# Combine stage: interleaving the first batch's expert-output split with the first group's softmax work on the Vector, Scalar and Tensor engines

A Trainium2 kernel in raw Bass, reviewed for correctness before it was run.

## The reference

~~~python
import numpy as np
import jax
import jax.numpy as jnp
def _softmax(x, axis=-1):
    return jax.nn.softmax(x, axis=axis)
def _gelu(x):
    return jax.nn.gelu(x, approximate=True)
def _silu(x):
    return jax.nn.silu(x)
def _sigmoid(x):
    return jax.nn.sigmoid(x)
def _layernorm(x, axis=-1, eps=1e-05):
    m = jnp.mean(x, axis=axis, keepdims=True)
    v = jnp.var(x, axis=axis, keepdims=True)
    return (x - m) / jnp.sqrt(v + eps)
def _scatter_add(tgt, idx, src, axis=0):
    return tgt.at[idx].add(src)
def _segment_sum(src, seg, n):
    return jax.ops.segment_sum(src, seg, n)
kernel_name = 'mk_macaron_d1_jaxref_r4_5ff95c'
def setup_inputs(seed: int=0):
    np.random.seed(seed)
    _w = jnp.asarray
    def _L0_attn_setup():
        import jax, jax.numpy as jnp
        import numpy as np
        CHUNK = 32
        key = jax.random.key(seed)
        ks = jax.random.split(key, 7)
        B, T, D = (4, 2048, 256)
        s = 1.0 / np.sqrt(D)
        return {'x': jax.random.normal(ks[0], (B, T, D), jnp.float32), 'W_q': jax.random.normal(ks[1], (D, D), jnp.float32) * s, 'W_k': jax.random.normal(ks[2], (D, D), jnp.float32) * s, 'W_v': jax.random.normal(ks[3], (D, D), jnp.float32) * s, 'W_g': jax.random.normal(ks[4], (D, D), jnp.float32) * s, 'W_o': jax.random.normal(ks[5], (D, D), jnp.float32) * s, 'log_decay': jax.random.normal(ks[6], (D,), jnp.float32) * 0.1}
    _L0_attn_in = _L0_attn_setup()
    def _L0_ffn_setup():
        import jax, jax.numpy as jnp
        import numpy as np
        B, N, D = (4, 1024, 256)
        E, S, F = (16, 64, 512)
        DO = 256
        EPS = 1e-05
        def _layernorm(x, g, b):
            mu = jnp.mean(x, axis=-1, keepdims=True)
            var = jnp.mean(jnp.square(x - mu), axis=-1, keepdims=True)
            return (x - mu) * jax.lax.rsqrt(var + EPS) * g + b
        key = jax.random.key(seed)
        ks = jax.random.split(key, 8)
        d = {'x': jax.random.normal(ks[0], (B, N, D), dtype=jnp.float32), 'norm_g': jnp.ones((D,), jnp.float32), 'norm_b': jnp.zeros((D,), jnp.float32), 'slot_g': jnp.ones((D,), jnp.float32), 'slot_b': jnp.zeros((D,), jnp.float32), 'scale': jnp.ones((1,), jnp.float32), 'slot_embeds': jax.random.normal(ks[1], (E, S, D), jnp.float32) / np.sqrt(D), 'Wg': jax.random.normal(ks[2], (E, D, F), jnp.float32) * np.sqrt(2.0 / (D + F)), 'bg': jnp.zeros((E, F), jnp.float32), 'Wu': jax.random.normal(ks[3], (E, D, F), jnp.float32) * np.sqrt(2.0 / (D + F)), 'bu': jnp.zeros((E, F), jnp.float32), 'Wd': jax.random.normal(ks[4], (E, F, DO), jnp.float32) * np.sqrt(2.0 / (F + DO)), 'bd': jnp.zeros((E, DO), jnp.float32)}
        return d
    _L0_ffn_in = _L0_ffn_setup()
    _d = {'L0_attn_x': _L0_attn_in['x'], 'L0_attn_W_q': _L0_attn_in['W_q'], 'L0_attn_W_k': _L0_attn_in['W_k'], 'L0_attn_W_v': _L0_attn_in['W_v'], 'L0_attn_W_g': _L0_attn_in['W_g'], 'L0_attn_W_o': _L0_attn_in['W_o'], 'L0_attn_log_decay': _L0_attn_in['log_decay'], 'L0_ffn_norm_g': _L0_ffn_in['norm_g'], 'L0_ffn_norm_b': _L0_ffn_in['norm_b'], 'L0_ffn_slot_g': _L0_ffn_in['slot_g'], 'L0_ffn_slot_b': _L0_ffn_in['slot_b'], 'L0_ffn_scale': _L0_ffn_in['scale'], 'L0_ffn_slot_embeds': _L0_ffn_in['slot_embeds'], 'L0_ffn_Wg': _L0_ffn_in['Wg'], 'L0_ffn_bg': _L0_ffn_in['bg'], 'L0_ffn_Wu': _L0_ffn_in['Wu'], 'L0_ffn_bu': _L0_ffn_in['bu'], 'L0_ffn_Wd': _L0_ffn_in['Wd'], 'L0_ffn_bd': _L0_ffn_in['bd']}
    _x0 = _d['L0_attn_x']
    _d['L0_attn_x'] = jax.random.normal(jax.random.fold_in(jax.random.key(seed), 1), (4, 2048, 256), dtype=_x0.dtype)
    del _x0
    return _d
def reference(L0_attn_x, L0_attn_W_q, L0_attn_W_k, L0_attn_W_v, L0_attn_W_g, L0_attn_W_o, L0_attn_log_decay, L0_ffn_norm_g, L0_ffn_norm_b, L0_ffn_slot_g, L0_ffn_slot_b, L0_ffn_scale, L0_ffn_slot_embeds, L0_ffn_Wg, L0_ffn_bg, L0_ffn_Wu, L0_ffn_bu, L0_ffn_Wd, L0_ffn_bd):
    def _L0_attn_ref(x, W_q, W_k, W_v, W_g, W_o, log_decay):
        import jax, jax.numpy as jnp
        import numpy as np
        CHUNK = 32
        B, T, D = x.shape
        C = CHUNK
        nc = T // C
        Q = x @ W_q.T
        K = x @ W_k.T
        V = x @ W_v.T
        decay = jax.lax.stop_gradient(jax.nn.sigmoid(log_decay[0]))
        pos = jnp.arange(C, dtype=x.dtype)
        diff = pos[:, None] - pos[None, :]
        mask = jnp.where(diff >= 0, decay ** diff, jnp.zeros((), x.dtype))
        Qc = Q.reshape(B, nc, C, D)
        Kc = K.reshape(B, nc, C, D)
        Vc = V.reshape(B, nc, C, D)
        S = jnp.einsum('bncd,bnkd->bnck', Qc, Kc) * mask
        O = jnp.einsum('bnck,bnkd->bncd', S, Vc).reshape(B, T, D)
        gate = jax.nn.sigmoid(x @ W_g.T)
        out = gate * O @ W_o.T + x
        return out
    def _L0_ffn_ref(x, norm_g, norm_b, slot_g, slot_b, scale, slot_embeds, Wg, bg, Wu, bu, Wd, bd):
        import jax, jax.numpy as jnp
        import numpy as np
        B, N, D = (4, 1024, 256)
        E, S, F = (16, 64, 512)
        DO = 256
        EPS = 1e-05
        def _layernorm(x, g, b):
            mu = jnp.mean(x, axis=-1, keepdims=True)
            var = jnp.mean(jnp.square(x - mu), axis=-1, keepdims=True)
            return (x - mu) * jax.lax.rsqrt(var + EPS) * g + b
        x = _layernorm(x, norm_g, norm_b)
        se = _layernorm(slot_embeds, slot_g, slot_b) * scale
        logits = jnp.einsum('bnd,esd->bnes', x, se)
        dispatch = jax.nn.softmax(logits, axis=1)
        combine = jax.nn.softmax(logits.reshape(x.shape[0], x.shape[1], -1), axis=-1)
        slots = jnp.einsum('bnd,bnes->besd', x, dispatch)
        gate = jax.nn.gelu(jnp.einsum('besd,edf->besf', slots, Wg) + bg[None, :, None, :], approximate=False)
        up = jnp.einsum('besd,edf->besf', slots, Wu) + bu[None, :, None, :]
        eout = jnp.einsum('besf,efo->beso', gate * up, Wd) + bd[None, :, None, :]
        eout = eout.reshape(eout.shape[0], -1, eout.shape[-1])
        return jnp.einsum('bns,bso->bno', combine, eout)
    x = L0_attn_x
    x = x + 0.5 * _L0_ffn_ref(_layernorm(x, axis=-1), L0_ffn_norm_g, L0_ffn_norm_b, L0_ffn_slot_g, L0_ffn_slot_b, L0_ffn_scale, L0_ffn_slot_embeds, L0_ffn_Wg, L0_ffn_bg, L0_ffn_Wu, L0_ffn_bu, L0_ffn_Wd, L0_ffn_bd)
    x = x + _L0_attn_ref(_layernorm(x, axis=-1), L0_attn_W_q, L0_attn_W_k, L0_attn_W_v, L0_attn_W_g, L0_attn_W_o, L0_attn_log_decay)
    x = x + 0.5 * _L0_ffn_ref(_layernorm(x, axis=-1), L0_ffn_norm_g, L0_ffn_norm_b, L0_ffn_slot_g, L0_ffn_slot_b, L0_ffn_scale, L0_ffn_slot_embeds, L0_ffn_Wg, L0_ffn_bg, L0_ffn_Wu, L0_ffn_bu, L0_ffn_Wd, L0_ffn_bd)
    return x
_drawn_inputs = setup_inputs
def setup_inputs(seed=0):
    import zlib
    import numpy as np
    out = dict(_drawn_inputs(seed))
    spreads = {'L0_ffn_norm_g': (1.0, 0.2),
     'L0_ffn_norm_b': (0.0, 0.1),
     'L0_ffn_slot_g': (1.0, 0.2),
     'L0_ffn_slot_b': (0.0, 0.1),
     'L0_ffn_bg': (0.0, 0.1),
     'L0_ffn_bu': (0.0, 0.1),
     'L0_ffn_bd': (0.0, 0.1)}
    factors = {}
    for name, (base, spread) in spreads.items():
        noise = np.random.default_rng([zlib.crc32(name.encode()), seed]).standard_normal(out[name].shape)
        drawn = base * np.exp(spread * noise) if base else spread * noise
        out[name] = jnp.asarray(drawn.astype(out[name].dtype))
    for name, factor in factors.items():
        out[name] = (out[name] * factor).astype(out[name].dtype)
    return out
~~~

## The kernel before

This version passed the check below.

Parts that the change does not touch are left out, as marked.

~~~python
from contextlib import ExitStack
import concourse.bass as bass
from concourse import mybir
F32 = mybir.dt.float32
F32R = mybir.dt.float32r
ALU = mybir.AluOpType
ACT = mybir.ActivationFunctionType
AX_X = mybir.AxisListType.X
P = 128
B, T, D = 4, 2048, 256
E, S, F = 16, 64, 512
CHUNK = 32
EPS = 1e-5
KD = D // P
KF = F // P
SL = E * S
NSC = SL // P
GT = 4
GN = GT * P
NG = T // GN
BANK = 512
HB = SL // BANK
DMA = 16
class Scope:
# ... lines 25 to 27 left out
    def sb(self, name, shape, dt=F32):
        return self.ctx.enter_context(self.nc.sbuf_tensor(self.tag + name, shape, dt))
    def ps(self, name, shape):
        return self.ctx.enter_context(self.nc.psum_tensor(self.tag + name, shape, F32))
    def sem(self, name):
        self.sems.append(self.nc.alloc_semaphore(self.tag + name))
# ... lines 34 to 46 left out
def setup_stage(nc, c, prm):
    with ExitStack() as ctx:
# ... lines 49 to 62 left out
        LOADS = 8 + 2 * KD
# ... lines 64 to 66 left out
        def _(sp):
# ... lines 68 to 73 left out
            sp.dma_start(norm_b[:, :], row(prm["norm_b"])).then_inc(loads, DMA)
            for name, v in (("gain", "norm_g"), ("shift", "norm_b")):
                for k in range(KD):
                    sp.dma_start(c[name][:, k:k + 1], prm[v][k * P:(k + 1) * P].rearrange("(p a) -> p a", a=1))\
# ... lines 78 to 152 left out
def route_stage(nc, c, tag, x_in, slots, neg_row_max, logits_dram, xn_dram):
    with ExitStack() as ctx:
# ... lines 155 to 189 left out
        LAST = B * NG - 1
        HALF = NSC // 2
# ... lines 192 to 395 left out
        def _(act):
# ... lines 397 to 413 left out
            def emit(b, fill, drain):
                for g in range(NG):
# ... lines 416 to 468 left out
                    if drain and g == NG - 1:
                        for k in range(KD):
                            for h in range(HB):
                                act.wait_ge(scaled, 1 + KD * HB * (b - 1) + HB * k + h + 1)
                                half = slots[:, k, h * (E // HB):(h + 1) * (E // HB), b - 1, :]
                                act.activation(half, half, ACT.Identity, bias=c["shift"][:, k:k + 1],
                                               scale=c["gain"][:, k:k + 1]).then_inc(slots_done, 1)
            batches(act, emit)
        @block.tensor
        def _(pe):
# ... lines 479 to 529 left out
            def emit(b, fill, drain):
                for g in range(NG):
# ... lines 532 to 565 left out
                    for t in range(GT):
                        if drain:
                            pe.wait_ge(e_lo_done, 1 + HB * (GT * j + t + 1))
                            if t < GT - 1:
                                transpose_exp(j, g, t + 1, fill)
                            elif g == NG - 1:
                                pe.wait_ge(diag_done, b)
                                for h in range(HB):
                                    pe.matmul(ps_t[h][:, :], c["ones"][:, :],
                                              diag[:, h * (BANK // P):(h + 1) * (BANK // P), :],
                                              start=True, stop=True).then_inc(inv_mm, 1)
                            elif not fill:
                                pe.wait_ge(exp_done, NSC * (j + 2))
                                transpose_exp(j + 1, g + 1, 0, False)
# ... lines 580 to 589 left out
def expert_stage(nc, c, tag, prm, slots, eout, neg_row_max, max_rows_dram):
    with ExitStack() as ctx:
# ... lines 592 to 599 left out
        R = B * S
# ... lines 601 to 753 left out
                        pe.wait_ge(hidden_out, KF * (e - 1) + f + 1)
                    cols = slice(f * P, (f + 1) * P)
                    for i, n in enumerate("gu"):
                        out = ps_h[f][:, i * R:(i + 1) * R]
                        for k in range(KD):
                            pe.matmul(out, hi[n][q][:, k, cols], in_hi[q][:, k, :], start=k == 0, stop=False)
                            pe.matmul(out, hi[n][q][:, k, cols], in_lo[q][:, k, :], start=False, stop=False)
                            mm = pe.matmul(out, lo[n][q][:, k, cols], in_hi[q][:, k, :], start=False, stop=k == KD - 1)
                    mm.then_inc(hidden_mm, 1)
            def down(e, q, first):
                pe.wait_ge(h_lo_done, e + 1)
                pe.wait_ge(down_lo, e + 1)
                if not first:
                    pe.wait_ge(eout_done, 1 + B * (e - 1))
                for r in range(R // P):
                    out, rows = ps_o[q][:, r * D:(r + 1) * D], slice(r * P, (r + 1) * P)
                    for f in range(KF):
                        pe.matmul(out, h_hi[q][:, f, rows], hi["d"][q][:, f, :], start=f == 0, stop=False)
                        pe.matmul(out, h_hi[q][:, f, rows], lo["d"][q][:, f, :], start=False, stop=False)
                        mm = pe.matmul(out, h_lo[q][:, f, rows], hi["d"][q][:, f, :], start=False, stop=f == KF - 1)
                mm.then_inc(down_mm, 1)
            pe.wait_ge(max_hi_done, 1)
            pe.wait_ge(max_lo_done, 1)
            pe.transpose(ps_m[:, 0:P], rd(max_parts[:, :, :]).rearrange("p h n -> p (h n)"), c["ident"][:, :]).then_inc(max_tr, 1)
            hidden(0, 0, True)
            hidden(1, 1, True)
            down(0, 0, True)
            with pe.Fori(1, E // 2) as pair:
                hidden(2 * pair, 0, False)
                down(2 * pair - 1, 1, False)
                hidden(2 * pair + 1, 1, False)
                down(2 * pair, 0, False)
            down(E - 1, 1, False)
def combine_stage(nc, c, tag, x_in, x_out, logits_dram, max_rows_dram, eout):
    NT = T // P
    W = 2 * D + 2
    LO = D + 2
    BY_POOL = (0, 2, 4, 6)
    BY_DVE = tuple(sc for sc in range(NSC) if sc not in BY_POOL)
    TAIL = 4
    AHEAD = 8
    LO_AHEAD = 4
    BEGIN = {0: [(t, 0) for t in range(GT - 1)],
             1: [(t, 1) for t in range(GT - 1)] + [(GT - 1, 0), (GT - 1, 1)]}
    with ExitStack() as ctx:
        al = Scope(nc, ctx, tag)
        lt = [al.sb(f"lt{i}", [P, NSC, GN]) for i in range(2)]
        e_hi, e_lo = al.sb("e_hi", [P, NSC, GN], F32R), al.sb("e_lo", [P, NSC, GN], F32R)
        xin = [al.sb(f"xin{i}", [P, GT, D]) for i in range(2)]
        xout = [al.sb(f"xout{i}", [P, GT, D]) for i in range(2)]
        eo = al.sb("eo", [P, 2, NSC, W], F32R)
        max_rows = [al.sb(f"max_rows{i}", [P, GN], F32R) for i in range(2)]
        ones = al.sb("ones", [P, P], F32R)
        half_inv = [al.sb(f"half_inv{t}", [P, 1]) for t in range(GT)]
        ps_r = [al.ps(f"ps_r{i}", [P, BANK]) for i in range(2)]
        ps_e = [al.ps(f"ps_e{i}", [P, BANK]) for i in range(2)]
        ps_y = [al.ps(f"ps_y{t}", [P, BANK]) for t in range(GT)]
        lt_loaded = [[al.sem(f"lt_loaded{i}{h}") for h in range(2)] for i in range(2)]
        rows_loaded = [al.sem(f"rows_loaded{i}") for i in range(2)]
        x_loaded = [al.sem(f"x_loaded{i}") for i in range(2)]
        stored = [al.sem(f"stored{i}") for i in range(2)]
        names = ("zeroed", "max_mm", "shifted", "exp_done", "hi_done", "lo_by_dve", "lo_by_pool",
                 "inv_done", "chunk_used", "mixed", "finished", "twos_done", "eo_hi_done", "eo_lo_first",
                 "eo_lo_done", "half_read")
        (zeroed, max_mm, shifted, exp_done, hi_done, lo_by_dve, lo_by_pool,
         inv_done, chunk_used, mixed, finished, twos_done, eo_hi_done, eo_lo_first,
         eo_lo_done, half_read) = (al.sem(n) for n in names)
        block = ctx.enter_context(nc.Block())
        LAST = B * NG - 1
        def batches(eng, emit):
            emit(0)
            with eng.Fori(1, B - 1) as b:
                emit(b)
            emit(B - 1)
        def exists(b, g, ahead):
            return not isinstance(b, int) or b * NG + g + ahead <= LAST
        def known(b, g):
            return b * NG + g if isinstance(b, int) else B * NG
        @block.sync
        def _(sp):
            x_g = x_in.rearrange("b (g p t) d -> (b g) p t d", g=NG, t=GT)
            y_g = x_out.rearrange("b (g p t) d -> (b g) p t d", g=NG, t=GT)
            def load_logits(n, par, h):
                half = slice(h * NSC // 2, (h + 1) * NSC // 2)
                sp.dma_start(lt[par][:, half, :], logits_dram[n][:, half, :]).then_inc(lt_loaded[par][h], DMA)
            def load_max_rows(n, par):
                sp.dma_start(rd(max_rows[par][0:2, :]), max_rows_dram[:, n, :]).then_inc(rows_loaded[par], DMA)
            def load_x(n, par):
                sp.dma_start(xin[par][:, :, :], x_g[n]).then_inc(x_loaded[par], DMA)
            def store(n, par):
                sp.wait_ge(finished, GT * (n + 1))
                sp.dma_start(y_g[n], xout[par][:, :, :]).then_inc(stored[par], DMA)
            load_logits(0, 0, 0)
            sp.wait_ge(zeroed, 2)
            load_max_rows(0, 0)
            load_logits(0, 0, 1)
            load_max_rows(1, 1)
            load_x(0, 0)
            load_logits(1, 1, 0)
            load_logits(1, 1, 1)
            load_x(1, 1)
            def emit(b):
                for g in range(NG):
                    i = b * NG + g
                    if known(b, g) >= 1:
                        store(i - 1, (g + 1) % 2)
                        if exists(b, g, 1):
                            load_x(i + 1, (g + 1) % 2)
                    if exists(b, g, 2):
                        sp.wait_ge(max_mm, i + 1)
                        load_max_rows(i + 2, g % 2)
                        for h in range(2):
                            sp.wait_ge(lo_by_pool, len(BY_POOL) * i + (h + 1) * len(BY_POOL) // 2)
                            sp.sem_inc(half_read, 1)
                            sp.wait_ge(exp_done, NSC * i + (h + 1) * NSC // 2)
                            load_logits(i + 2, g % 2, h)
            batches(sp, emit)
            store(LAST, 1)
            for s in stored:
                sp.wait_ge(s, B * NG // 2 * DMA)
        @block.gpsimd
        def _(pool):
            def lo_part(n, par, sc):
                pool.wait_ge(hi_done, NSC * n + sc + 1)
                pool.tensor_tensor(e_lo[:, sc, :], lt[par][:, sc, :], rd(e_hi[:, sc, :]),
                                   ALU.subtract).then_inc(lo_by_pool, 1)
            def slot_out_lo(b, par, sc):
                pool.wait_ge(eo_hi_done, NSC * b + sc + 1)
                pool.tensor_tensor(eo[:, par, sc, LO:W], eout[:, b, sc, :], rd(eo[:, par, sc, 0:D]),
                                   ALU.subtract).then_inc(eo_lo_done, 1)
            for par in range(2):
                pool.memset(rd(max_rows[par][:, :]), 0.0).then_inc(zeroed, 1)
            pool.memset(rd(ones[:, :]), 1.0).then_inc(twos_done, 1)
            pool.memset(rd(eo[:, :, :, D:LO]), 2.0).then_inc(twos_done, 1)
            def emit(b):
                for g in range(NG):
                    i = b * NG + g
                    for m, sc in enumerate(BY_POOL):
                        lo_part(i, g % 2, sc)
                        if exists(b, 0, NG) and m == 1:
                            for k in range(NSC // NG):
                                slot_out_lo(b + 1, (b + 1) % 2, NSC // NG * g + k)
            batches(pool, emit)
        @block.vector
        def _(dve):
            def shift(n, par, sc):
                if sc == 0:
                    dve.wait_ge(max_mm, n + 1)
                if sc % (NSC // 2) == 0:
                    dve.wait_ge(lt_loaded[par][sc // (NSC // 2)], DMA * (n // 2 + 1))
                dve.tensor_tensor(lt[par][:, sc, :], lt[par][:, sc, :], ps_r[par][:, :], ALU.add).then_inc(shifted, 1)
            def lo_part(n, par, sc):
                dve.wait_ge(hi_done, NSC * n + sc + 1)
                dve.tensor_tensor(e_lo[:, sc, :], ps_e[BY_DVE.index(sc) % 2][:, :], rd(e_hi[:, sc, :]),
                                  ALU.subtract).then_inc(lo_by_dve, 1)
            def finish(n, par, t, first):
                dve.wait_ge(mixed, GT * n + t + 1)
                dve.reciprocal(half_inv[t][:, :], ps_y[t][:, D:D + 1]).then_inc(inv_done, 1)
                if t == 0:
                    dve.wait_ge(x_loaded[par], DMA * (n // 2 + 1))
                    if not first:
                        dve.wait_ge(stored[par], DMA * (n // 2))
                dve.wait_ge(inv_done, GT * n + t + 1)
                dve.scalar_tensor_tensor(out=xout[par][:, t, :], in0=ps_y[t][:, 0:D], scalar=half_inv[t][:, :],
                                         in1=xin[par][:, t, :], op0=ALU.mult, op1=ALU.add).then_inc(finished, 1)
            for sc in range(AHEAD):
                shift(0, 0, sc)
            for sc in range(NSC):
                dve.wait_ge(eo_hi_done, sc + 1)
                dve.tensor_tensor(eo[:, 0, sc, LO:W], eout[:, 0, sc, :], rd(eo[:, 0, sc, 0:D]), ALU.subtract)\
                   .then_inc(eo_lo_first, 1)
            for sc in range(LO_AHEAD):
                if sc in BY_DVE:
                    lo_part(0, 0, sc)
            def emit(b):
                for g in range(NG):
                    i = b * NG + g
                    n = known(b, g)
                    for sc in range(NSC):
                        nxt = (sc + AHEAD) // NSC
                        if exists(b, g, nxt):
                            shift(i + nxt, (g + nxt) % 2, (sc + AHEAD) % NSC)
                        nxt = (sc + LO_AHEAD) // NSC
                        if exists(b, g, nxt) and (sc + LO_AHEAD) % NSC in BY_DVE:
                            lo_part(i + nxt, (g + nxt) % 2, (sc + LO_AHEAD) % NSC)
                        if sc >= NSC - 2:
                            for t in range(1) if sc == NSC - 2 else range(1, GT):
                                finish(i, g % 2, t, n < 2)
            batches(dve, emit)
        @block.scalar
        def _(act):
            def slot_out_hi(b, par, sc):
                act.activation(eo[:, par, sc, 0:D], eout[:, b, sc, :], ACT.Copy).then_inc(eo_hi_done, 1)
            def exponential(n, par, sc, first):
                act.wait_ge(shifted, NSC * n + sc + 1)
                if sc in BY_DVE:
                    k = BY_DVE.index(sc)
                    if not (first and k < 2):
                        act.wait_ge(lo_by_dve, len(BY_DVE) * n + k - 1)
                    act.activation(ps_e[k % 2][:, :], lt[par][:, sc, :], ACT.Exp).then_inc(exp_done, 1)
                else:
                    act.activation(lt[par][:, sc, :], lt[par][:, sc, :], ACT.Exp).then_inc(exp_done, 1)
            def hi_part(n, par, sc, first):
                act.wait_ge(exp_done, NSC * n + sc + 1)
                if not first:
                    if sc < TAIL:
                        act.wait_ge(chunk_used, TAIL * (n - 1) + sc + 1)
                    else:
                        act.wait_ge(mixed, GT * n)
                src = ps_e[BY_DVE.index(sc) % 2][:, :] if sc in BY_DVE else lt[par][:, sc, :]
                act.activation(e_hi[:, sc, :], src, ACT.Copy).then_inc(hi_done, 1)
            for sc in range(NSC):
                slot_out_hi(0, 0, sc)
            exponential(0, 0, 0, True)
            def emit(b):
                for g in range(NG):
                    i = b * NG + g
                    for sc in range(NSC):
                        nxt = (sc + 1) // NSC
                        if exists(b, g, nxt):
                            exponential(i + nxt, (g + nxt) % 2, (sc + 1) % NSC, known(b, g) + nxt == 0)
                        hi_part(i, g % 2, sc, known(b, g) == 0)
                        if exists(b, 0, NG) and sc == TAIL - 1:
                            if g == 0 and known(b, g) > 0:
                                act.wait_ge(mixed, NT * b)
                            for k in range(NSC // NG):
                                slot_out_hi(b + 1, (b + 1) % 2, NSC // NG * g + k)
            batches(act, emit)
        @block.tensor
        def _(pe):
            def spread_max(n, par, first):
                pe.wait_ge(rows_loaded[par], DMA * (n // 2 + 1))
                if not first:
                    pe.wait_ge(shifted, NSC * (n - 1))
                pe.matmul(ps_r[par][:, :], ones[:, :], max_rows[par][:, :], start=True, stop=True).then_inc(max_mm, 1)
            def by_hi(n, bpar, t, sc):
                tile = slice(t * P, (t + 1) * P)
                pe.matmul(ps_y[t][:, 0:LO], e_hi[:, sc, tile], eo[:, bpar, sc, 0:LO], start=sc == 0, stop=False)
                return pe.matmul(ps_y[t][:, 0:D], e_hi[:, sc, tile], eo[:, bpar, sc, LO:W], start=False, stop=False)
            def by_lo(n, bpar, t, sc):
                tile = slice(t * P, (t + 1) * P)
                return pe.matmul(ps_y[t][:, 0:LO], e_lo[:, sc, tile], eo[:, bpar, sc, 0:LO], start=False, stop=sc == NSC - 1)
            def lo_ready(n, sc):
                if sc in BY_POOL:
                    pe.wait_ge(lo_by_pool, len(BY_POOL) * n + BY_POOL.index(sc) + 1)
                else:
                    pe.wait_ge(lo_by_dve, len(BY_DVE) * n + BY_DVE.index(sc) + 1)
            pe.wait_ge(twos_done, 2)
            spread_max(0, 0, True)
            spread_max(1, 1, True)
            def emit(b):
                for g in range(NG):
                    i = b * NG + g
                    bpar = b % 2
                    if g == 0 and known(b, g) == 0:
                        pe.wait_ge(eo_lo_first, NSC)
                    elif g == 0:
                        pe.wait_ge(eo_lo_done, NSC * b)
                    for sc in range(TAIL + 1):
                        pe.wait_ge(hi_done, NSC * i + sc + 1)
                        for t, k in BEGIN.get(sc, [(t, sc) for t in range(GT)]):
                            if k == 0 and known(b, g) > 0:
                                pe.wait_ge(finished, GT * (i - 1) + t + 1)
                            by_hi(i, bpar, t, k)
                        if sc >= 1:
                            lo_ready(i, sc - 1)
                            for t in range(GT):
                                mm = by_lo(i, bpar, t, sc - 1)
                            mm.then_inc(chunk_used, 1)
                    if exists(b, g, 2):
                        spread_max(i + 2, g % 2, False)
                    for t in range(GT):
                        for sc in range(TAIL + 1, NSC):
                            if t == 0:
                                pe.wait_ge(hi_done, NSC * i + sc + 1)
                            by_hi(i, bpar, t, sc)
                        for sc in range(TAIL, NSC):
                            if t == 0:
                                lo_ready(i, sc)
                            mm = by_lo(i, bpar, t, sc)
                        mm.then_inc(mixed, 1)
            batches(pe, emit)
def attention_stage(nc, c, tag, prm, x_in, x_out):
    NGR = B * NG
    with ExitStack() as ctx:
        al = Scope(nc, ctx, tag)
        w_raw = {n: al.sb(f"w_{n}", [P, KD, D]) for n in "qkvgo"}
        w_hi = {n: al.sb(f"hi_{n}", [P, KD, D], F32R) for n in "mvgo"}
        w_lo = {n: al.sb(f"lo_{n}", [P, KD, D], F32R) for n in "mvgo"}
        ld, zcol = al.sb("ld", [P, 1]), al.sb("zcol", [P, 6])
        steps, mask = al.sb("steps", [P, P]), al.sb("mask", [P, P])
        xin = [al.sb(f"xin{i}", [P, GT, D]) for i in range(2)]
        xn = [al.sb(f"xn{i}", [P, GT, D]) for i in range(2)]
        base = [al.sb(f"base{i}", [P, GT, D]) for i in range(2)]
        xout = [al.sb(f"xout{i}", [P, GT, D]) for i in range(2)]
        xT_hi = [al.sb(f"xT_hi{i}", [P, KD, GN], F32R) for i in range(2)]
        xT_lo = [al.sb(f"xT_lo{i}", [P, KD, GN], F32R) for i in range(2)]
        xT = [al.sb(f"xT{i}", [P, KD, GN]) for i in range(2)]
        qT, v = al.sb("qT", [P, KD, GN]), al.sb("v", [P, GT, D])
        gate = [al.sb(f"gate{i}", [P, KD, GN]) for i in range(2)]
        sc = al.sb("sc", [P, GT, P])
        o, o_hi, o_lo = al.sb("o", [P, KD, GN]), al.sb("o_hi", [P, KD, GN], F32R), al.sb("o_lo", [P, KD, GN], F32R)
        stats, mv = al.sb("stats", [P, GT, 6]), [al.sb(f"mv{i}", [P, GT, 2]) for i in range(2)]
        var_eps, rstd = al.sb("var_eps", [P, GT]), [al.sb(f"rstd{i}", [P, GT]) for i in range(2)]
        ps = [al.ps(f"ps{i}", [P, BANK]) for i in range(8)]
        ps_t, ps_q, ps_v, ps_g = ps[0:2], ps[2:4], ps[4:6], ps[6:8]
        def weights_block():
            with ExitStack() as wctx:
                wa = Scope(nc, wctx, tag + "w_")
                loaded, w_tr, hi_done, lo_done = (wa.sem(n) for n in ("loaded", "w_tr", "hi_done", "lo_done"))
                z_step, a_step, steps_done, mask_done = (wa.sem(n) for n in ("z_step", "a_step", "steps_done", "mask_done"))
                block = wctx.enter_context(nc.Block())
                jobs = [(n, k) for n in "mvgo" for k in range(KD)]
                @block.sync
                def _(sp):
                    for n in "qkvgo":
                        sp.dma_start(w_raw[n][:, :, :], prm["W_" + n].rearrange("(k p) d -> p k d", p=P)).then_inc(loaded, DMA)
                    sp.dma_start(ld[:, :], prm["log_decay"][0:1].rearrange("(a n) -> a n", a=1).to_broadcast([P, 1]))                      .then_inc(loaded, DMA)
                    sp.wait_ge(loaded, 6 * DMA)
                @block.gpsimd
                def _(pool):
                    pool.iota(steps[:, :], [[1, P]], base=0, channel_multiplier=-1,
                              allow_small_or_imprecise_dtypes=True).then_inc(steps_done, 1)
                    pool.wait_ge(a_step, 3)
                    blocks = mask[:, :].rearrange("p (c i) -> p c i", i=CHUNK)
                    pool.affine_select(out=mask[:, :], in_=mask[:, :], compare_op=ALU.is_ge, fill=0.0, base=0,
                                       pattern=[[1, P]], channel_multiplier=-1).then_inc(mask_done, 1)
                    pool.wait_ge(mask_done, 1)
                    pool.affine_select(out=blocks, in_=blocks, compare_op=ALU.is_ge, fill=0.0, base=0,
                                       pattern=[[-CHUNK, P // CHUNK], [0, CHUNK]], channel_multiplier=1).then_inc(mask_done, 1)
                @block.scalar
                def _(act):
                    act.wait_ge(z_step, 2)
                    act.activation(zcol[:, 2:3], zcol[:, 1:2], ACT.Exp, scale=-1.0).then_inc(a_step, 1)
                    act.wait_ge(a_step, 1)
                    act.activation(zcol[:, 3:4], zcol[:, 2:3], ACT.Ln, bias=c["ones"][:, 0:1]).then_inc(a_step, 1)
                    act.wait_ge(z_step, 5)
                    act.activation(mask[:, :], steps[:, :], ACT.Exp, scale=zcol[:, 4:5]).then_inc(a_step, 1)
                    for n, (w, k) in enumerate(jobs):
                        act.wait_ge(w_tr, n + 1)
                        act.activation(w_hi[w][:, k, :], ps[n][:, 0:D], ACT.Copy).then_inc(hi_done, 1)
                @block.vector
                def _(dve):
                    dve.wait_ge(loaded, 6 * DMA)
                    dve.tensor_scalar(zcol[:, 0:1], ld[:, :], -1.0, 0.0, ALU.mult, ALU.max).then_inc(z_step, 1)
                    dve.wait_ge(z_step, 1)
                    dve.scalar_tensor_tensor(out=zcol[:, 1:2], in0=zcol[:, 0:1], scalar=2.0, in1=ld[:, :],
                                             op0=ALU.mult, op1=ALU.add).then_inc(z_step, 1)
                    dve.wait_ge(a_step, 2)
                    dve.tensor_tensor(zcol[:, 5:6], zcol[:, 0:1], zcol[:, 3:4], ALU.add).then_inc(z_step, 1)
                    dve.wait_ge(z_step, 3)
                    dve.tensor_scalar(zcol[:, 4:5], zcol[:, 5:6], -1.0, None, ALU.mult).then_inc(z_step, 1)
                    dve.wait_ge(steps_done, 1)
                    dve.tensor_scalar(steps[:, :], steps[:, :], 0.0, None, ALU.max).then_inc(z_step, 1)
                    for n, (w, k) in enumerate(jobs):
                        dve.wait_ge(hi_done, n + 1)
                        dve.tensor_tensor(w_lo[w][:, k, :], ps[n][:, 0:D], rd(w_hi[w][:, k, :]), ALU.subtract).then_inc(lo_done, 1)
                @block.tensor
                def _(pe):
                    pe.wait_ge(loaded, 6 * DMA)
                    for n, (w, k) in enumerate(jobs):
                        cols = slice(k * P, (k + 1) * P)
                        for j in range(KD):
                            if w == "m":
                                mm = pe.matmul(ps[n][:, 0:D], w_raw["q"][:, j, cols], w_raw["k"][:, j, :],
                                               start=j == 0, stop=j == KD - 1)
                            else:
                                mm = pe.transpose(ps[n][:, j * P:(j + 1) * P], w_raw[w][:, j, cols], c["ident"][:, :])
                        mm.then_inc(w_tr, 1)
        weights_block()
        x_loaded = [al.sem(f"x_loaded{i}") for i in range(2)]
        stored = [al.sem(f"stored{i}") for i in range(2)]
        names = ("stats_done", "mv_done", "var_done", "rstd_done", "xn_done", "base_done", "xT_tr", "xT_hi_done",
                 "xT_lo_done", "xT_out", "q_mm", "q_out", "gate_mm", "gate_done", "v_mm", "v_out",
                 "s_mm", "s_masked", "o_mm", "o_gated", "o_hi_done", "o_lo_done", "y_mm", "y_done")
        (stats_done, mv_done, var_done, rstd_done, xn_done, base_done, xT_tr, xT_hi_done,
         xT_lo_done, xT_out, q_mm, q_out, gate_mm, gate_done, v_mm, v_out,
         s_mm, s_masked, o_mm, o_gated, o_hi_done, o_lo_done, y_mm, y_done) = (al.sem(n) for n in names)
        block = ctx.enter_context(nc.Block())
        def groups(eng, emit):
            emit(0, 0, False, 2)
            emit(1, 1, True, 2)
            with eng.Fori(1, NGR // 2 - 1) as pair:
                for q in range(2):
                    emit(2 * pair + q, q, True, 2)
            emit(NGR - 2, 0, True, 1)
            emit(NGR - 1, 1, True, 0)
        @block.sync
        def _(sp):
            x_g = x_in.rearrange("b (g t p) d -> (b g) p t d", g=NG, t=GT)
            y_g = x_out.rearrange("b (g t p) d -> (b g) p t d", g=NG, t=GT)
            for n in range(2):
                sp.dma_start(xin[n][:, :, :], x_g[n]).then_inc(x_loaded[n], DMA)
            def emit(g, q, before, ahead):
                if ahead == 2:
                    sp.wait_ge(base_done, g + 1)
                    sp.dma_start(xin[q][:, :, :], x_g[g + 2]).then_inc(x_loaded[q], DMA)
                if before:
                    sp.wait_ge(y_done, KD * g)
                    sp.dma_start(y_g[g - 1], xout[1 - q][:, :, :]).then_inc(stored[1 - q], DMA)
            groups(sp, emit)
            sp.wait_ge(y_done, KD * NGR)
            sp.dma_start(y_g[NGR - 1], xout[1][:, :, :]).then_inc(stored[1], DMA)
            for s in stored:
                sp.wait_ge(s, 1 + NGR // 2 * DMA)
        @block.gpsimd
        def _(pool):
            def norm_scale(g, q):
                pool_wait(pool, c, mv_done, GT * (g + 1))
                pool.tensor_scalar(var_eps[:, :], mv[q][:, :, 1], 1.0, EPS, ALU.mult, ALU.add).then_inc(var_done, 1)
                pool.wait_ge(var_done, g + 1)
                pool.tensor_tensor(rstd[q][:, :], var_eps[:, :], c["minus_half"][:, 0:GT], ALU.pow).then_inc(rstd_done, 1)
            def residual(g, q, first):
                pool.wait_ge(xn_done, g + 1)
                if not first:
                    pool.wait_ge(y_done, KD * (g - 1))
                pool.tensor_tensor(base[q][:, :, :], xin[q][:, :, :], xn[q][:, :, :], ALU.add).then_inc(base_done, 1)
            norm_scale(0, 0)
            residual(0, 0, True)
            def emit(g, q, before, ahead):
                if ahead >= 1:
                    norm_scale(g + 1, 1 - q)
                    residual(g + 1, 1 - q, not before)
            groups(pool, emit)
        @block.vector
        def _(dve):
            def token_stats(g, q):
                dve.wait_ge(x_loaded[q], DMA * (g // 2 + 1))
                for t in range(GT):
                    dve.bn_stats(stats[:, t, :], xin[q][:, t, :]).then_inc(stats_done, 1)
                dve_wait(dve, c, stats_done, GT * (g + 1))
                for t in range(GT):
                    dve.bn_aggr(mv[q][:, t, :], stats[:, t, :]).then_inc(mv_done, 1)
            def normalize(g, q, first):
                dve.wait_ge(rstd_done, g + 1)
                dve.wait_ge(mv_done, GT * (g + 1))
                if not first:
                    dve.wait_ge(xT_tr, KD * (g - 1))
                    dve.wait_ge(base_done, g - 1)
                for t in range(GT):
                    last = dve.tensor_scalar(xn[q][:, t, :], xin[q][:, t, :], mv[q][:, t, 0:1],
# ... lines 1195 to 1347 left out
def feed_forward(nc, c, tag, prm, x_in, x_out, scratch):
    with ExitStack() as ctx:
        neg_row_max = ctx.enter_context(nc.sbuf_tensor(tag + "neg_row_max", [P, B, NG, GT], F32))
        with nc.sbuf_tensor(tag + "slots", [P, KD, E, B, S], F32) as slots:
            route_stage(nc, c, tag + "r_", x_in, slots, neg_row_max, scratch["logits"], scratch["normalized"])
            eout = ctx.enter_context(nc.sbuf_tensor(tag + "eout", [P, B, NSC, D], F32, side="right"))
            expert_stage(nc, c, tag + "e_", prm, slots, eout, neg_row_max, scratch["max_rows"])
        combine_stage(nc, c, tag + "c_", x_in, x_out, scratch["logits"], scratch["max_rows"], eout)
def macaron_kernel(nc, prm, out):
    with ExitStack() as ctx:
        al = Scope(nc, ctx, "")
        c = {n: al.sb(n, [P, w]) for n, w in (("ident", P), ("ones", P), ("minus_half", 8), ("dve_carrier", 1), ("pool_carrier", 2),
                                              ("gain", KD), ("shift", KD), ("slot_shift", NSC),
                                              ("biases", 2 * E * KF))}
        c["emb_hi"], c["emb_lo"] = al.sb("emb_hi", [P, KD, SL], F32R), al.sb("emb_lo", [P, KD, SL], F32R)
        scratch = {"logits": nc.dram_tensor("logits", (B * NG, P, NSC, GN), F32, kind="Internal").ap(),
                   "max_rows": nc.dram_tensor("max_rows", (2, B * NG, GN), F32, kind="Internal").ap(),
                   "normalized": nc.dram_tensor("normalized", (B * NG, P, GT, D), F32, kind="Internal").ap()}
        x_a = nc.dram_tensor("x_after_ffn", (B, T, D), F32, kind="Internal").ap()
        x_b = nc.dram_tensor("x_after_attention", (B, T, D), F32, kind="Internal").ap()
# ... lines 1368 to 1371 left out
_INS = {"x": "L0_attn_x", "W_q": "L0_attn_W_q", "W_k": "L0_attn_W_k", "W_v": "L0_attn_W_v", "W_g": "L0_attn_W_g",
# ... lines 1373 to 1376 left out
def kernel(**inputs):
# ... lines 1378 to 1383 left out
    for short, name in _INS.items():
        a = _np.ascontiguousarray(inputs[name])
        arrays[f"in_{name}"] = a
        prm[short] = nc.dram_tensor(f"in_{name}", a.shape, _mybir.dt.from_np(a.dtype), kind="ExternalInput").ap()
    out = nc.dram_tensor("out", (B, T, D), _mybir.dt.float32, kind="ExternalOutput").ap()
# ... lines 1389 to 1392 left out
~~~

## The change

The change shortens the start of the combine stage. Previously the Scalar engine rounded all eight slot chunks of batch 0 before its first exponential, the Vector engine formed all eight remainders in one block, and the Tensor engine waited for all of them. Now each chunk's high part, low part, shift and exponential are issued in turn. The matrix multiplies wait only for the chunk they are about to use, so the Tensor engine can begin sooner.

~~~diff
--- before.py
+++ after.py
@@ -915,16 +915,17 @@
                         dve.wait_ge(stored[par], DMA * (n // 2))
                 dve.wait_ge(inv_done, GT * n + t + 1)
                 dve.scalar_tensor_tensor(out=xout[par][:, t, :], in0=ps_y[t][:, 0:D], scalar=half_inv[t][:, :],
                                          in1=xin[par][:, t, :], op0=ALU.mult, op1=ALU.add).then_inc(finished, 1)
-            for sc in range(AHEAD):
-                shift(0, 0, sc)
+            shift(0, 0, 0)
+            shift(0, 0, 1)
             for sc in range(NSC):
                 dve.wait_ge(eo_hi_done, sc + 1)
                 dve.tensor_tensor(eo[:, 0, sc, LO:W], eout[:, 0, sc, :], rd(eo[:, 0, sc, 0:D]), ALU.subtract)\
                    .then_inc(eo_lo_first, 1)
-            for sc in range(LO_AHEAD):
-                if sc in BY_DVE:
+                if sc + 2 < AHEAD:
+                    shift(0, 0, sc + 2)
+                if sc < LO_AHEAD and sc in BY_DVE:
                     lo_part(0, 0, sc)
             def emit(b):
                 for g in range(NG):
                     i = b * NG + g
@@ -961,18 +962,19 @@
                     else:
                         act.wait_ge(mixed, GT * n)
                 src = ps_e[BY_DVE.index(sc) % 2][:, :] if sc in BY_DVE else lt[par][:, sc, :]
                 act.activation(e_hi[:, sc, :], src, ACT.Copy).then_inc(hi_done, 1)
-            for sc in range(NSC):
-                slot_out_hi(0, 0, sc)
+            slot_out_hi(0, 0, 0)
             exponential(0, 0, 0, True)
             def emit(b):
                 for g in range(NG):
                     i = b * NG + g
                     for sc in range(NSC):
                         nxt = (sc + 1) // NSC
                         if exists(b, g, nxt):
                             exponential(i + nxt, (g + nxt) % 2, (sc + 1) % NSC, known(b, g) + nxt == 0)
+                        if known(b, g) == 0 and sc + 1 < NSC:
+                            slot_out_hi(0, 0, sc + 1)
                         hi_part(i, g % 2, sc, known(b, g) == 0)
                         if exists(b, 0, NG) and sc == TAIL - 1:
                             if g == 0 and known(b, g) > 0:
                                 act.wait_ge(mixed, NT * b)
@@ -1004,14 +1006,14 @@
             def emit(b):
                 for g in range(NG):
                     i = b * NG + g
                     bpar = b % 2
-                    if g == 0 and known(b, g) == 0:
-                        pe.wait_ge(eo_lo_first, NSC)
-                    elif g == 0:
+                    if g == 0 and known(b, g) > 0:
                         pe.wait_ge(eo_lo_done, NSC * b)
                     for sc in range(TAIL + 1):
                         pe.wait_ge(hi_done, NSC * i + sc + 1)
+                        if known(b, g) == 0:
+                            pe.wait_ge(eo_lo_first, sc + 1)
                         for t, k in BEGIN.get(sc, [(t, sc) for t in range(GT)]):
                             if k == 0 and known(b, g) > 0:
                                 pe.wait_ge(finished, GT * (i - 1) + t + 1)
                             by_hi(i, bpar, t, k)
@@ -1025,8 +1027,10 @@
                     for t in range(GT):
                         for sc in range(TAIL + 1, NSC):
                             if t == 0:
                                 pe.wait_ge(hi_done, NSC * i + sc + 1)
+                                if known(b, g) == 0:
+                                    pe.wait_ge(eo_lo_first, sc + 1)
                             by_hi(i, bpar, t, sc)
                         for sc in range(TAIL, NSC):
                             if t == 0:
                                 lo_ready(i, sc)
~~~

## The check

The check is the build for the chip, then a run in the instruction-level simulator with its race detector on. The run must end, and the outputs must be finite and agree with the reference within bounds. The ways it can end:

A. it passes
B. a data race: two accesses to the same memory (SBUF, PSUM or DRAM) that nothing orders, a PSUM bank conflict among them
C. a semaphore race: a wait that different increments can meet, or an increment or clear that is not ordered with a wait and can change what the wait sees
D. deadlock or hang: instructions wait on each other for ever, whether the build finds the cycle, the simulator stops, or the run times out
E. NaN or inf turns up in an output or on the way
F. wrong values: finite, but they differ from the reference by more than the check allows
G. a read of memory that was never written or still holds another tile's data, or an access out of bounds
H. the build refuses the kernel: no space, an operand or instruction that the hardware rules do not allow, or a check of the builder such as low-precision accumulation
I. the chip stops the program with an error

## The review, before the run

**Liveness of the prologue.** DVE runs shift 0 and shift 1. Then, for each `sc`, it waits `eo_hi_done >= sc + 1`, forms the low part, runs shift `sc + 2`, and runs `lo_part` for chunks 1 and 3.
- ACT's `exponential(0,0,k)` needs `shifted >= k + 1`. Shift `k` is issued at DVE step `k - 2`, which needs only `eo_hi_done >= k - 1`, so there is no cycle.
- `lo_part(0,0,1)` needs `hi_done >= 2`, and ACT reaches that with three shifts done. `lo_part(0,0,3)` needs `hi_done >= 4`, which needs `shifted >= 5`; shift 4 precedes it.
- `exponential` of chunk 5 needs `lo_by_dve >= 1`, already supplied. No deadlock found.

**PSUM.**
- `ps_e[0]` is rewritten by chunk 5 only after `lo_by_dve >= 1`, and `ps_e[1]` by chunk 7 only after 2. Both are safe.
- `ps_r[0]` is refilled by `spread_max(2, 0, False)` only after `shifted >= 8`. Safe.
- `ps_y` is still guarded by `finished`.

**Logit loads.** Shifts 0 and 4 still wait on `lt_loaded[0][0]` and `lt_loaded[0][1]`. The order of reloads in SP is unchanged.

**PE waits.** `eo_lo_first` reaches 8, and the waits `sc + 1` cover chunks 0 to 7, in the head loop and then in the `t == 0` loop. `known(b, g) == 0` holds only for batch 0, group 0. Later batches keep `eo_lo_done >= NSC * b`.

**`eo_hi_done`.** This semaphore deserves the least trust. Waiters assume that increment number `NSC * b + sc + 1` belongs to chunk `sc` of batch `b`. That was true when all eight `slot_out_hi(0, 0, sc)` came first. Now they sit inside group 0, and the same loop body also issues the next batch's chunks at `sc == TAIL - 1`. `exists(0, 0, NG)` is true because 4 <= 15, and the `mixed` wait is skipped in batch 0. The ACT order is:
- Before `emit`: chunk (0,0), count 1.
- `sc` = 0, 1, 2, 3: chunks (0,1) to (0,4), counts 2 to 5.
- Still at `sc = 3`, after `hi_part`: `slot_out_hi(b + 1, ...)` for (1,0) and (1,1), counts 6 and 7.
- `sc` = 4, 5, 6: chunks (0,5), (0,6), (0,7), counts 8, 9, 10.

DVE step `sc = 5` waits `eo_hi_done >= 6`, which (1,0) meets. It then reads `rd(eo[:, 0, 5, 0:D])`, which ACT has not yet been shown to write. Step 6 waits for 7, met by (1,1). Step 7 waits for 8, met by (0,5). All three reads lack an ordering with their producing `activation`.

No other edge closes this. The latest ACT event DVE otherwise knows of is `hi_part` of chunk 3, through `hi_done >= 4` in `lo_part(0,0,3)`, and that precedes the (0,5) write. DVE's later step, shift 6, waits on nothing newer from ACT.

The overlap is also real in time. After `hi_part(3)`, ACT still runs two 256-column copies and a 512-column exponential before (0,5). Meanwhile DVE has one 512-column subtract, one 256-column subtract and one 512-column add. The two finish close together, and the read may well come first.

The increments all come from ACT in program order, so the semaphore itself is not ambiguous. The fault is an unordered read and write of SBUF, which the race detector should report. On a chip, wrong low parts for chunks 5 to 7 could follow.

Pool's waits of 9 and 10 for (1,0) and (1,1) are now merely late. After group 0 the total is back to the old 10.

**Numerics and shapes.** Operands and arithmetic are unchanged.

Chances: A 4%, B 83%, C 4%, D 1%, E 2%, F 3%, G 2%, H 1%, I 0%.

Forecast: B

## The result

The version failed with a data race.

~~~text
RaceCondition: Single-core race (core 0)
READ(f1c_eo) without proper synchronization with prior op WRITE(f1c_eo) which is Activation instruction #657, but this READ is only synchronized with Activation instructions through #654.
Prior Instruction I-7635 : ACT Activation out=[dt.float32r@f1c_eo_set+2570:[[8224, 128], [1, 256]]] in=[dt.float32@f1eout_set+1280:[[8192, 128], [1, 256]], 0, 1, 0] func=ActivationFunctionType.Copy  update:S[f1c_eo_hi_done]++1
Current Instruction I-7033 : DVE TensorTensor wait:S[f1c_eo_hi_done]>=6 out=[dt.float32r@f1c_eo_set+2828:[[8224, 128], [1, 256]]] in=[dt.float32@f1eout_set+1280:[[8192, 128], [1, 256]], dt.float32@f1c_eo_set+2570:[[8224, 128], [1, 256]]] op=AluOpType.subtract  update:S[f1c_eo_lo_first]++1
~~~

## The repair

A later version passed the same check. Against the failing version:

~~~diff
--- before.py
+++ after.py
@@ -807,22 +807,22 @@
         half_inv = [al.sb(f"half_inv{t}", [P, 1]) for t in range(GT)]
         ps_r = [al.ps(f"ps_r{i}", [P, BANK]) for i in range(2)]
         ps_e = [al.ps(f"ps_e{i}", [P, BANK]) for i in range(2)]
         ps_y = [al.ps(f"ps_y{t}", [P, BANK]) for t in range(GT)]
         lt_loaded = [[al.sem(f"lt_loaded{i}{h}") for h in range(2)] for i in range(2)]
         rows_loaded = [al.sem(f"rows_loaded{i}") for i in range(2)]
         x_loaded = [al.sem(f"x_loaded{i}") for i in range(2)]
         stored = [al.sem(f"stored{i}") for i in range(2)]
         names = ("zeroed", "max_mm", "shifted", "exp_done", "hi_done", "lo_by_dve", "lo_by_pool",
-                 "inv_done", "chunk_used", "mixed", "finished", "twos_done", "eo_hi_done", "eo_lo_first",
+                 "inv_done", "chunk_used", "mixed", "finished", "twos_done", "eo_hi_first", "eo_hi_done", "eo_lo_first",
                  "eo_lo_done", "half_read")
         (zeroed, max_mm, shifted, exp_done, hi_done, lo_by_dve, lo_by_pool,
-         inv_done, chunk_used, mixed, finished, twos_done, eo_hi_done, eo_lo_first,
+         inv_done, chunk_used, mixed, finished, twos_done, eo_hi_first, eo_hi_done, eo_lo_first,
          eo_lo_done, half_read) = (al.sem(n) for n in names)
         block = ctx.enter_context(nc.Block())
         LAST = B * NG - 1
         def batches(eng, emit):
             emit(0)
             with eng.Fori(1, B - 1) as b:
                 emit(b)
             emit(B - 1)
         def exists(b, g, ahead):
@@ -872,19 +872,19 @@
             for s in stored:
                 sp.wait_ge(s, B * NG // 2 * DMA)
         @block.gpsimd
         def _(pool):
             def lo_part(n, par, sc):
                 pool.wait_ge(hi_done, NSC * n + sc + 1)
                 pool.tensor_tensor(e_lo[:, sc, :], lt[par][:, sc, :], rd(e_hi[:, sc, :]),
                                    ALU.subtract).then_inc(lo_by_pool, 1)
             def slot_out_lo(b, par, sc):
-                pool.wait_ge(eo_hi_done, NSC * b + sc + 1)
+                pool.wait_ge(eo_hi_done, NSC * (b - 1) + sc + 1)
                 pool.tensor_tensor(eo[:, par, sc, LO:W], eout[:, b, sc, :], rd(eo[:, par, sc, 0:D]),
                                    ALU.subtract).then_inc(eo_lo_done, 1)
             for par in range(2):
                 pool.memset(rd(max_rows[par][:, :]), 0.0).then_inc(zeroed, 1)
             pool.memset(rd(ones[:, :]), 1.0).then_inc(twos_done, 1)
             pool.memset(rd(eo[:, :, :, D:LO]), 2.0).then_inc(twos_done, 1)
             def emit(b):
                 for g in range(NG):
                     i = b * NG + g
@@ -913,19 +913,19 @@
                     dve.wait_ge(x_loaded[par], DMA * (n // 2 + 1))
                     if not first:
                         dve.wait_ge(stored[par], DMA * (n // 2))
                 dve.wait_ge(inv_done, GT * n + t + 1)
                 dve.scalar_tensor_tensor(out=xout[par][:, t, :], in0=ps_y[t][:, 0:D], scalar=half_inv[t][:, :],
                                          in1=xin[par][:, t, :], op0=ALU.mult, op1=ALU.add).then_inc(finished, 1)
             shift(0, 0, 0)
             shift(0, 0, 1)
             for sc in range(NSC):
-                dve.wait_ge(eo_hi_done, sc + 1)
+                dve.wait_ge(eo_hi_first, sc + 1)
                 dve.tensor_tensor(eo[:, 0, sc, LO:W], eout[:, 0, sc, :], rd(eo[:, 0, sc, 0:D]), ALU.subtract)\
                    .then_inc(eo_lo_first, 1)
                 if sc + 2 < AHEAD:
                     shift(0, 0, sc + 2)
                 if sc < LO_AHEAD and sc in BY_DVE:
                     lo_part(0, 0, sc)
             def emit(b):
                 for g in range(NG):
                     i = b * NG + g
@@ -937,18 +937,20 @@
                         nxt = (sc + LO_AHEAD) // NSC
                         if exists(b, g, nxt) and (sc + LO_AHEAD) % NSC in BY_DVE:
                             lo_part(i + nxt, (g + nxt) % 2, (sc + LO_AHEAD) % NSC)
                         if sc >= NSC - 2:
                             for t in range(1) if sc == NSC - 2 else range(1, GT):
                                 finish(i, g % 2, t, n < 2)
             batches(dve, emit)
         @block.scalar
         def _(act):
+            def first_out_hi(sc):
+                act.activation(eo[:, 0, sc, 0:D], eout[:, 0, sc, :], ACT.Copy).then_inc(eo_hi_first, 1)
             def slot_out_hi(b, par, sc):
                 act.activation(eo[:, par, sc, 0:D], eout[:, b, sc, :], ACT.Copy).then_inc(eo_hi_done, 1)
             def exponential(n, par, sc, first):
                 act.wait_ge(shifted, NSC * n + sc + 1)
                 if sc in BY_DVE:
                     k = BY_DVE.index(sc)
                     if not (first and k < 2):
                         act.wait_ge(lo_by_dve, len(BY_DVE) * n + k - 1)
                     act.activation(ps_e[k % 2][:, :], lt[par][:, sc, :], ACT.Exp).then_inc(exp_done, 1)
@@ -957,29 +959,29 @@
             def hi_part(n, par, sc, first):
                 act.wait_ge(exp_done, NSC * n + sc + 1)
                 if not first:
                     if sc < TAIL:
                         act.wait_ge(chunk_used, TAIL * (n - 1) + sc + 1)
                     else:
                         act.wait_ge(mixed, GT * n)
                 src = ps_e[BY_DVE.index(sc) % 2][:, :] if sc in BY_DVE else lt[par][:, sc, :]
                 act.activation(e_hi[:, sc, :], src, ACT.Copy).then_inc(hi_done, 1)
-            slot_out_hi(0, 0, 0)
+            first_out_hi(0)
             exponential(0, 0, 0, True)
             def emit(b):
                 for g in range(NG):
                     i = b * NG + g
                     for sc in range(NSC):
                         nxt = (sc + 1) // NSC
                         if exists(b, g, nxt):
                             exponential(i + nxt, (g + nxt) % 2, (sc + 1) % NSC, known(b, g) + nxt == 0)
                         if known(b, g) == 0 and sc + 1 < NSC:
-                            slot_out_hi(0, 0, sc + 1)
+                            first_out_hi(sc + 1)
                         hi_part(i, g % 2, sc, known(b, g) == 0)
                         if exists(b, 0, NG) and sc == TAIL - 1:
                             if g == 0 and known(b, g) > 0:
                                 act.wait_ge(mixed, NT * b)
                             for k in range(NSC // NG):
                                 slot_out_hi(b + 1, (b + 1) % 2, NSC // NG * g + k)
             batches(act, emit)
         @block.tensor
         def _(pe):
~~~

## Which parts matter

Each of these was run through the same check:

- only the part of the repair at lines 816 to 819 (from `"inv_done", "chunk_used", "mixed", "finished", "twos_done", "eo_hi_don`) of the failing version: failed with a data race, as before
- only the part of the repair at lines 881 to 881 (from `pool.wait_ge(eo_hi_done, NSC * b + sc + 1)`) of the failing version: read memory that it had not written, or went out of bounds ("RuntimeError: Attempt to read data for sbuf tensor f1c_eo (id: 106) accessed memory that's potentially conflicting with /   - f1e_lo_d0 (line 29, ")
- the repair without its part at lines 881 to 881 (from `pool.wait_ge(eo_hi_done, NSC * b + sc + 1)`) of the failing version: deadlocked ("DeadlockException: Deadlock detected! / simulate(): machine quiescent with 55 timeline(s) still parked — deadlock: /   core 0 I-6381: parked on SemWait { wait: SyncWait { sync_type: semaphore, id: 116, ant_name: Some("f1c_lo_by_pool"), wait_mode: sem_ge_imm, wait_value: Some(4), wait_reg: None }, receive_overhead_ns: 0 }")
- the repair without its part at lines 922 to 922 (from `dve.wait_ge(eo_hi_done, sc + 1)`) of the failing version: deadlocked ("DeadlockException: Deadlock detected! / simulate(): machine quiescent with 52 timeline(s) still parked — deadlock: /   core 0 I-6377: parked on SemWait { wait: SyncWait { sync_type: semaphore, id: 116, ant_name: Some("f1c_lo_by_pool"), wait_mode: sem_ge_imm, wait_value: Some(2), wait_reg: None }, receive_overhead_ns: 0 }")
- the repair without its part at lines 966 to 966 (from `slot_out_hi(0, 0, 0)`) of the failing version: read memory that it had not written, or went out of bounds ("RuntimeError: Attempt to read data for sbuf tensor f1c_eo (id: 106) accessed memory that's potentially conflicting with /   - f1e_lo_d0 (line 29, ")
- the repair without its part at lines 976 to 976 (from `slot_out_hi(0, 0, sc + 1)`) of the failing version: deadlocked ("DeadlockException: Deadlock detected! / simulate(): machine quiescent with 65 timeline(s) still parked — deadlock: /   core 0 I-6377: parked on SemWait { wait: SyncWait { sync_type: semaphore, id: 116, ant_name: Some("f1c_lo_by_pool"), wait_mode: sem_ge_imm, wait_value: Some(2), wait_reg: None }, receive_overhead_ns: 0 }")

## Why

**The fault.** `eo_hi_done` is one counter for two streams of chunks. DVE's `dve.wait_ge(eo_hi_done, sc + 1)` assumes that increment `sc + 1` belongs to chunk `sc` of batch 0. That held while all eight `slot_out_hi(0, 0, sc)` were issued before `emit`.

The change moved seven of them into group 0 as `slot_out_hi(0, 0, sc + 1)`. The same loop body, at `sc == TAIL - 1`, also issues `slot_out_hi(b + 1, ...)` on the same semaphore. ACT's increments then run:

- (0,0) before `emit`: 1.
- (0,1) to (0,4), at `sc` = 0 to 3: 2 to 5.
- (1,0) and (1,1), still at `sc` = 3: 6 and 7.
- (0,5), (0,6), (0,7), at `sc` = 4 to 6: 8 to 10.

DVE's step `sc = 5` waits for 6, which (1,0) meets.

**The message.** The read starts at 2570 = 5 × 514 in `eo`, with `W` = 514. Its other input starts at 1280 = 5 × 256 in `eout`. Its output starts at 2828 = 2570 + `LO`. This is chunk 5 of batch 0, and the printed wait is `>=6`.

From (1,0), the ACT activations that follow are (1,1), the exponential of chunk 5, and the write of (0,5). The write is three after the one waited on, which agrees with #657 against #654. By the same count, step 6 is released by (1,1) and step 7 by (0,5). The message reports step 5 alone.

**The repair.** It separates the streams.

- The names lines add `eo_hi_first`. Alone they change nothing: the same race came back.
- `first_out_hi(0)`, `first_out_hi(sc + 1)` and `dve.wait_ge(eo_hi_first, sc + 1)` remove the race. Batch 0 now has its own counter, so increment `sc + 1` is chunk `sc` again. This orders the write before the read; it does not merely quiet the detector.
- `NSC * (b - 1) + sc + 1` follows from the split, because `eo_hi_done` now starts with batch 1. It does not address the reported race.

**The partial runs.**

- Pool line alone: the wait for (1,0) becomes 1, which (0,0) meets. Pool then reads `eo` where the bytes are still tied to `f1e_lo_d0`.
- Without the Pool line: in code order Pool waits for 9 before `lo_part` of chunk 4. The ninth increment comes in batch 1, after ACT's `act.wait_ge(mixed, NT * b)`. `mixed` needs PE, which needs Pool's later `lo_part`. So Pool waits for ACT, ACT for PE, and PE for Pool. The printed wait of 4 on `lo_by_pool` fits SP's second half for group 0, since PE would stop earlier, at 3.
- Without the DVE line: DVE waits for `eo_hi_done` 1 before shift 2. ACT's `exponential` of chunk 2 needs `shifted` 3 and stands before ACT's first `slot_out_hi`. They wait for each other.
- Without `first_out_hi(0)`: the stray increment meets Pool's wait of 1, giving the same unwritten read.
- Without `first_out_hi(sc + 1)`: `eo_hi_first` stops at 1 and DVE waits for 2 before shift 3. ACT's `exponential` of chunk 3 needs that shift.

The parts therefore stand together once the split is made. The PE waits on `eo_lo_first` are unchanged by the repair.

**Not settled.** The message calls the write the prior instruction and the read the current one, which suggests that the simulator took the write first in this run. It does not show what values would have followed in the other order.

## On a chip

Yes, it can do harm: DVE could read `eo` chunks 5 to 7 before ACT has written them, and the low parts would be formed from old bytes, so the high and low parts would no longer add up to `eout`. The Trainium skill's architecture overview says the engines run in parallel and that unsynchronised access to the same memory is a real hazard; the missing order is in the code. Whether the timing on a chip loses the race was not run.

## The review in hindsight

The forecast was right. The deciding step was listing ACT's increments in issue order and finding "Still at `sc = 3`, after `hi_part`: `slot_out_hi(b + 1, ...)` for (1,0) and (1,1), counts 6 and 7". From that it named DVE step 5, the wait of 6 and chunk 5, which is the instruction in the message.

It then looked for another edge that could order the read. It found only `hi_done >= 4` from chunk 3, which comes before the write, so the race followed from the code rather than from timing.

It also separated this from a semaphore race, because every increment comes from ACT in program order. Its remark that Pool's waits of 9 and 10 are merely late holds by count: (1,0) and (1,1) are issued before increments 9 and 10. No real flaw stands out.

## What to carry to other kernels

When a producer's loop is interleaved with other work, list every increment of each semaphore in the new issue order and check that the increment a wait counts to is the one whose data is read, or that of a later compute instruction on the same engine. A counter shared by two streams keeps its meaning only while the streams stay in the order the waits assume. If the streams are split onto two semaphores, rebase every waiter on both: in the runs above, a repair missing one producer or waiter line deadlocked or read unwritten memory.
